# A change to a kernel

A Trainium2 kernel in raw Bass. Each change is traced through the code before it is run; then its result is given, and at the end why.

## The inputs

From the reference program:

~~~python
kernel_name = 'mk_flamingo_gated_d2_seqx_r8_c51c4e'
~~~

The reference program's inputs, by name, type and shape:

~~~text
x: float32 [8, 128, 512]
ctx_4096: float32 [8, 128, 512]
g_xattn: float32 [2]
g_ffn: float32 [2]
L0_xattn_Wq: float32 [512, 4096]
L0_xattn_Wk: float32 [512, 1024]
L0_xattn_Wv: float32 [512, 1024]
L0_xattn_Wo: float32 [4096, 512]
L0_xattn_q_norm_w: float32 [128]
L0_xattn_k_norm_w: float32 [128]
L0_ffn_A: float32 [8, 16, 512]
L0_ffn_B: float32 [8, 512, 16]
L0_ffn_Wr: float32 [8, 512]
L0_ffn_br: float32 [8]
L1_xattn_Wq: float32 [1536, 512]
L1_xattn_Wk: float32 [384, 512]
L1_xattn_Wv: float32 [384, 512]
L1_xattn_Wo: float32 [512, 1536]
L1_ffn_W_gate: float16 [1792, 512]
L1_ffn_W_up: float16 [1792, 512]
L1_ffn_W_down: float16 [512, 1792]
~~~

## The kernel

This version passes the check below. Parts that the changes do not touch are left out, as marked.

~~~python
from contextlib import ExitStack
import concourse.bass as bass
from concourse import mybir
F32 = mybir.dt.float32
F32R = mybir.dt.float32r
F16 = mybir.dt.float16
ALU = mybir.AluOpType
ACT = mybir.ActivationFunctionType
AX = mybir.AxisListType
P = 128
BATCH, SEQ, D = 8, 128, 512
KC = D // P
NT = BATCH
TOK = BATCH * SEQ
NH = 4
# ... lines 16 to 19 left out
EARLY = 2
LN_EPS = 1e-5
RMS_EPS = 1e-6
# ... lines 23 to 26 left out
MT = FF // P
MS, ML = 9, 12
# ... lines 29 to 34 stand in the diff
        self.name, self.groups, self.hd, self.normed, self.gate = name, groups, head_dim, normed, gate
        self.qw = NH * head_dim
        self.kvw = 2 * head_dim
        self.oc = self.qw // P
        self.op = 1 if head_dim == P else 1 + self.oc
        self.tiles = groups * NT
L0 = Layer("a", 8, 128, True, 0)
L1 = Layer("c", 4, 96, False, 1)
class AttentionSems:
    def __init__(self, sem, normed):
# ... lines 45 to 50 stand in the diff
        self.wq_hi = sem("wq_hi")
        self.wq_lo = sem("wq_lo")
        self.wq_lo_rest = sem("wq_lo_rest")
        self.wkv_hi = sem("wkv_hi")
        self.wkv_lo = sem("wkv_lo")
# ... lines 56 to 60 left out
        self.kn_done = sem("kn_done")
        self.kt_done = sem("kt_done")
# ... lines 63 to 74 stand in the diff
        self.sc_done = sem("sc_done")
        self.pa_done = sem("pa_done")
        self.pb_done = sem("pb_done")
        self.turned = [sem(f"turned{i}") for i in range(2)]
        self.cast_done = [sem(f"cast_done{i}") for i in range(2)]
# ... lines 80 to 84 left out
class NormSems:
    def __init__(self, sem):
# ... lines 87 to 91 left out
        self.turned = sem("turned")
        self.hi = sem("hi")
        self.lo = sem("lo")
# ... lines 95 to 100 stand in the diff
def earlier(L, g, b):
    if b == 0 and isinstance(g, int) and g == 0:
        return (L0, L0.groups - 1, NT - 1) if L is L1 else None
    return (L, g, b - 1)
def starts(g, b):
# ... lines 106 to 117 stand in the diff
                              n - 3 if 0 <= n - 3 < NT else None,
                              n - 4 if 0 <= n - 4 < NT else None)
    if is_at(L, g, L1, L1.groups - 1):
        norm = (3, b - 2) if b >= 2 else None
    return norm, lora, second
def build(nc, a):
    with ExitStack() as ctx:
        def sb(name, n, dt=F32):
            return ctx.enter_context(nc.sbuf_tensor(name, [P, n], dt))
        def sem(name):
            return ctx.enter_context(nc.semaphore(name))
# ... lines 129 to 133 left out
        def chunks(ap, n):
            return ap.rearrange("p (k n) -> p k n", k=n)
# ... lines 136 to 150 left out
        qT = [pair(NH * P, NH) for _ in range(2)]
# ... lines 152 to 196 left out
        scratch = sb("scratch", 3072)
        probs = chunks(scratch[:, 0:1024], NH)
        qn = scratch[:, 1024:1536]
        kn = scratch[:, 1536:1792]
        xn = [scratch[:, 1792 + 512 * i:2304 + 512 * i] for i in range(2)]
        lora_act = [scratch[:, 2816 + P * i:2816 + P * (i + 1)] for i in range(2)]
        pieces = sb("pieces", 2 * NH * KV, F16)
        piece = pieces[:, :].rearrange("p (i c h n) -> p i c h n", i=2, c=2, h=2)
# ... lines 205 to 210 stand in the diff
        half_neg = sb("half_neg", NH)
        gates = sb("gates", 4)
        tg = sb("tg", 4)
        tg_lora = sb("tg_lora", 1)
        tg_attn = sb("tg_attn", 2)
        qkw = sb("qkw", 3)
# ... lines 217 to 222 left out
        kvar = sb("kvar", 4)
        kr = sb("kr", 4)
        qsum = sb("qsum", 8)
# ... lines 226 to 232 stand in the diff
        sums_in = sb("sums_in", NH)
        lg = sb("lg", 2 * EXPERTS)
        lmx = sb("lmx", 2)
        lsum = sb("lsum", 2)
        lrs = sb("lrs", 2)
        bank = [ctx.enter_context(nc.psum_tensor(f"bank{i}", [P, 512], F32)) for i in range(8)]
# ... lines 239 to 250 left out
        in_small, in_lora = sem("in_small"), sem("in_lora")
# ... lines 252 to 254 left out
        tanh_done, scalars = sem("tanh_done"), sem("scalars")
        ctx_hi, ctx_lo = sem("ctx_hi"), sem("ctx_lo")
        norm = [NormSems(lambda what, n=n: sem(f"norm{n}_{what}")) for n in range(4)]
        attn = {L.name: AttentionSems(lambda what, L=L: sem(f"{L.name}_{what}"), L.normed) for L in (L0, L1)}
# ... lines 259 to 270 left out
        def load_context(eng, t):
            src = a["ctx_t"].rearrange("(k p) n -> p k n", p=P)
            eng.dma_start(context_slot(t), src[:, :, t * P:(t + 1) * P]).then_inc(in_ctx[t % CS], 16)
# ... lines 274 to 294 left out
        def load_q(eng, L, g, half):
            k = slice(2 * half, 2 * half + 2)
            return eng.dma_start(rawq(L)[:, k, :], q_src(L, g)[:, k, :]).then_inc(attn[L.name].in_q, 16)
# ... lines 298 to 302 left out
        def wait_prior(eng, L, g, b, pick, per):
            if not starts(g, b):
                eng.wait_ge(pick(attn[L.name]), count(g, b, per, 0))
            elif L is L1:
                eng.wait_ge(pick(attn[L0.name]), L0.tiles * per)
# ... lines 308 to 317 left out
        def _(sp):
            x_src = a["x"].rearrange("(t p) d -> p t d", p=P)
            out_dst = a["out"].rearrange("(t p) d -> p t d", p=P)
            def turn(L, n):
                s = attn[L.name]
                for i in range(2):
                    sp.wait_ge(s.pb_done, NH * n + 2 * i + 2)
                    if n > 0:
# ... lines 326 to 331 stand in the diff
            load_q(sp, L0, 0, 0)
            load_q(sp, L0, 0, 1)
            for n, name in enumerate(("g_xattn", "g_ffn")):
                sp.dma_start(gates[:, 2 * n:2 * n + 2], a[name].partition_broadcast(P)).then_inc(in_small, 16)
            for n, name in enumerate(("q_norm_w", "k_norm_w")):
                sp.dma_start(qkw[:, n:n + 1], a[name].rearrange("(p a) -> p a", a=1)).then_inc(in_small, 16)
            sp.dma_start(bias_r[:, :], a["lora_bias"].partition_broadcast(P)).then_inc(in_small, 16)
# ... lines 339 to 353 stand in the diff
            sp.dma_start(out_dst[:, 0:NB, :], xt[:, 0:NB, :]).then_inc(out_done, 16)
            for t in range(NB, NT):
                sp.wait_ge(ff_added, t + 1)
                sp.dma_start(out_dst[:, t, :], xt[:, t, :]).then_inc(out_done, 16)
            sp.wait_ge(out_done, 16 * (1 + NT - NB))
        @block.tensor
        def _(pe):
# ... lines 361 to 375 left out
            def norm_turn(n, t):
# ... lines 377 to 385 left out
            def kv_proj(L, g, b):
# ... lines 387 to 392 left out
                for i, src in enumerate((cT, xT)):
# ... lines 394 to 398 left out
                    for k in range(KC):
                        if tile == 0 and i == 0 and k % 2 == 0:
                            pe.wait_ge(s.wkv_lo, gb * 2 + (k // 2 + 1))
                        last = mm3(out, tile_of(src, k, tile), cols(wkv, k, L.kvw), start=k == 0, stop=k == KC - 1)
                last.then_inc(s.kv_done, 1)
# ... lines 404 to 413 stand in the diff
                    if tile == 0 and k >= 2:
                        pe.wait_ge(s.wq_lo_rest, gb * 2 + (k - 1))
                    last = mm3(bank[6][:, 0:L.qw], tile_of(xT, k, tile), cols(wq, k, L.qw),
                               start=k == 0, stop=k == KC - 1)
                last.then_inc(s.q_done, 1)
# ... lines 419 to 425 left out
            def q_turn(L, g, b):
                s = attn[L.name]
                pe.wait_ge(s.qcp_done, count(g, b, 1, 1))
                for h in range(NH):
                    last = pe.transpose(bank[6][0:L.hd, h * P:(h + 1) * P], qn[:, h * L.hd:(h + 1) * L.hd],
                                        ident[:, :])
                last.then_inc(s.qt_done, 1)
# ... lines 433 to 439 stand in the diff
                               at(qT[b % 2], slice(0, L.hd), h, slice(None)),
                               at(kT[b % 2], slice(0, L.hd), 0, slice(None)), start=True, stop=True)
                    if h % 2:
                        last.then_inc(s.s_done, 1)
# ... lines 444 to 487 left out
            def lora_project_out(t):
                pe.wait_ge(lora_lo, t + 1)
                mm3(bank[2][:, :], at(tT, slice(None), 0, slice(None)),
# ... lines 491 to 497 stand in the diff
                    lora_project(lora)
                if one is not None:
                    scores(*one)
                if second is not None:
                    wait_prior(pe, L, g, b, lambda s: s.olo_done, prev[0].op)
                    norm_turn(2, second)
# ... lines 504 to 511 stand in the diff
                if lora is not None:
                    lora_turn(lora)
                values(L, g, b, second)
                if prev is not None:
# ... lines 516 to 523 stand in the diff
            norm_turn(0, 1)
            awake(10)
# ... lines 526 to 538 stand in the diff
                if m < MS:
                    pe.wait_ge(ff_cast, 2 * m + 2)
# ... lines 541 to 600 left out
        def _(act):
            def copy(out, in_):
                return act.activation(out, in_, ACT.Copy)
            def norm_hi(n, t):
                act.wait_ge(norm[n].turned, t + 1)
                copy(xT[0][:, :, t * P:(t + 1) * P], chunks(bank[norm_bank(n, t)][:, :], KC)
                     ).then_inc(norm[n].hi, 1)
# ... lines 608 to 610 left out
            def kv_evac(L, g, b):
                s, hd = attn[L.name], L.hd
                act.wait_ge(s.kv_done, count(g, b, 1, 1))
                ps = bank[7]
                if L.normed:
                    for i in range(2):
                        act.activation(kn[:, i * hd:(i + 1) * hd], ps[:, i * L.kvw:i * L.kvw + hd], ACT.Square,
                                       accum_out=ksum[:, 2 * (b % 2) + i:2 * (b % 2) + i + 1]
                                       ).then_inc(s.ksq_done, 1)
                copy(v_parts(L, b)[0], chunks(ps[:, 0:2 * L.kvw], 2)[:, :, hd:L.kvw]).then_inc(s.vhi_done, 1)
            def q_evac(L, g, b):
                s, hd = attn[L.name], L.hd
# ... lines 623 to 635 stand in the diff
                out, ps = kT[b % 2][0][0:L.hd, 0, :], bank[7][0:L.hd, 0:KV]
                if L.normed:
                    act.activation(out, ps, ACT.Copy, scale=qkw[:, 2:3]).then_inc(s.khi_done, 1)
                else:
                    copy(out, ps).then_inc(s.khi_done, 1)
            def qt_evac(L, g, b):
                s = attn[L.name]
                act.wait_ge(s.qt_done, count(g, b, 1, 1))
                copy(flat(qT[b % 2][0])[0:L.hd, :], bank[6][0:L.hd, :]).then_inc(s.qthi_done, 1)
            def exps(L, g, b, i):
# ... lines 646 to 654 stand in the diff
                act.wait_ge(s.rs_done, count(g, b, 2, i + 1))
                wait_prior(act, L, g, b, lambda s: s.turned[i], 16)
                for h in range(2):
                    n = 2 * i + h
                    act.activation(piece[:, i, 0, h, :], probs[:, n, :], ACT.Copy, scale=rs[:, n:n + 1]
                                   ).then_inc(s.pa_done, 1)
# ... lines 661 to 667 left out
            def kv_hi(L, g, i):
                s = attn[L.name]
                act.wait_ge(s.in_kv, g * 16 + 16)
                sl = slice(i * 2 * L.kvw, (i + 1) * 2 * L.kvw)
                copy(flat(wkv[0])[:, sl], raw_kv[:, sl]).then_inc(s.wkv_hi, 1)
            def q_hi(L, g, k):
                s = attn[L.name]
                act.wait_ge(s.in_q, g * 32 + 32)
                sl = slice(k * L.qw, (k + 1) * L.qw)
                copy(flat(wq[0])[:, sl], raw_q[:, sl]).then_inc(s.wq_hi, 1)
            def o_hi(L, g, c):
                s = attn[L.name]
                act.wait_ge(s.in_o, g * 32 + 32)
                copy(wo[0][:, c, :], rawo(L)[:, c, :]).then_inc(s.wo_hi, 1)
# ... lines 682 to 685 left out
            def lora_act_hi(t):
                act.wait_ge(lora_turned, t + 1)
                copy(tT[0][:, 0, :], bank[2][:, 0:P]).then_inc(lora_hi, 1)
            def router_exp(t):
                l8 = lg[:, (t % 2) * EXPERTS:(t % 2 + 1) * EXPERTS]
                act.wait_ge(lora_max, t + 1)
                act.activation(l8, l8, ACT.Exp, bias=lmx[:, t % 2:t % 2 + 1],
# ... lines 693 to 700 stand in the diff
                if b == 0 and is_at(L, g, L0, L0.groups - 1):
                    s = attn[L0.name]
                    act.wait_ge(s.wq_lo, L0.groups * 2)
                    act.wait_ge(s.wq_lo_rest, L0.groups * 2)
                    act.wait_ge(s.wkv_lo, L0.groups * 2)
# ... lines 706 to 714 left out
                if two is not None:
                    kv_evac(*two)
# ... lines 717 to 732 stand in the diff
                    exps(*one, 1)
                if new_o and L.oc > 3:
# ... lines 735 to 764 stand in the diff
                if b == 1:
                    act.wait_ge(s.wq_lo, L1.groups * 2)
                    act.wait_ge(s.wq_lo_rest, L1.groups * 2)
# ... lines 768 to 778 left out
            def load_next(L, g, b):
                s = attn[L.name]
                if not isinstance(g, int) or g < L.groups - 1:
                    nl, ng = L, g + 1
                elif L is L0:
                    nl, ng = L1, 0
# ... lines 785 to 799 stand in the diff
            for t in range(EARLY):
                load_context(act, t)
# ... lines 802 to 805 left out
            norm_hi(0, 1)
            context_hi(1)
# ... lines 808 to 830 stand in the diff
                act.wait_ge(ff_gate, n + 1)
                if n >= 2:
                    act.wait_ge(ff_lo, n - 1)
                act.activation(hidden[n % 2], bank[6 if n < 3 else 4 + n % 2][:, :], ACT.Sigmoid).then_inc(ff_sig, 1)
# ... lines 835 to 860 left out
        def _(dve):
            def low(out, in_, hi):
                return dve.tensor_tensor(out, in_, hi.bitcast(F32), ALU.subtract)
            def norm_stats(n, t):
# ... lines 865 to 875 left out
            def norm_scale(n, t):
                dve.wait_ge(norm[n].rstd, t + 1)
                if n in (1, 2) and t >= 1:
                    dve.wait_ge(norm[n].turned, t)
                if n in (0, 3) and t >= 2:
                    dve.wait_ge(norm[n].turned, t - 1)
                dve.tensor_scalar(xn[xn_slot(n, t)], xt[:, t, :], moments[:, 2 * t:2 * t + 1], rstd[:, t:t + 1],
                                  ALU.subtract, ALU.mult).then_inc(norm[n].xn, 1)
            def norm_low(n, t):
                sl = slice(t * P, (t + 1) * P)
                dve.wait_ge(norm[n].hi, t + 1)
                low(xT[1][:, :, sl], chunks(bank[norm_bank(n, t)][:, :], KC), xT[0][:, :, sl]
                    ).then_inc(norm[n].lo, 1)
# ... lines 889 to 892 left out
            def kv_low(L, g, b):
                s, hd = attn[L.name], L.hd
# ... lines 895 to 898 left out
                if L.normed:
                    dve.wait_ge(s.kr_done, count(g, b, 1, 1))
                for i in range(2):
                    out, k_rows = kn[:, i * hd:(i + 1) * hd], ps[:, i * L.kvw:i * L.kvw + hd]
                    if L.normed:
# ... lines 904 to 910 stand in the diff
                ps = bank[7][0:L.hd, 0:KV]
                hi, lo = (w[0:L.hd, 0, :] for w in kT[b % 2])
                if L.normed:
                    dve.scalar_tensor_tensor(lo, ps, qkw[:, 2:3], hi.bitcast(F32),
                                             ALU.mult, ALU.subtract).then_inc(s.klo_done, 1)
                else:
                    low(lo, ps, hi).then_inc(s.klo_done, 1)
            def qt_low(L, g, b):
                s = attn[L.name]
# ... lines 920 to 957 stand in the diff
                    dve.scalar_tensor_tensor(piece[:, i, 1, h, :], probs[:, n, :], rs[:, n:n + 1],
                                             piece[:, i, 0, h, :], ALU.mult, ALU.subtract).then_inc(s.pb_done, 1)
# ... lines 960 to 994 left out
            def q_lo(L, g, k):
                s = attn[L.name]
                sl = slice(k * L.qw, (k + 1) * L.qw)
                dve.wait_ge(s.wq_hi, g * KC + (k + 1))
                low(flat(wq[1])[:, sl], raw_q[:, sl], flat(wq[0])[:, sl]
# ... lines 1000 to 1008 stand in the diff
                    norm_scale(2, second)
# ... lines 1010 to 1022 left out
                if second is not None:
                    norm_low(2, second)
# ... lines 1025 to 1044 stand in the diff
                    norm_low(*beside_norm)
                if prev is not None:
# ... lines 1047 to 1062 stand in the diff
            norm_scale(0, 0)
            norm_scale(0, 1)
            for i in range(2):
                sl = slice(i * 2 * L0.kvw, (i + 1) * 2 * L0.kvw)
                dve.wait_ge(s.wkv_hi, i + 1)
                low(flat(wkv[1])[:, sl], raw_kv[:, sl], flat(wkv[0])[:, sl]).then_inc(s.wkv_lo, 1)
            context_low(0)
            norm_low(0, 0)
            norm_low(0, 1)
            context_low(1)
# ... lines 1073 to 1102 stand in the diff
                dve.wait_ge(ff_sig, n + 1)
                dve.tensor_tensor(hidden[n % 2], bank[6 if n < 3 else 4 + n % 2][:, :], hidden[n % 2], ALU.mult
# ... lines 1105 to 1116 left out
                                         ).then_inc(ff_added, 1)
            g = L1.groups - 1
# ... lines 1119 to 1128 stand in the diff
            hidden_lo(0)
# ... lines 1130 to 1162 left out
        def _(pool):
            def norm_rstd(n, t):
                pool.wait_ge(norm[n].moments, t + 1)
                pool.tensor_scalar(var_e[:, t:t + 1], moments[:, 2 * t + 1:2 * t + 2], LN_EPS, None, ALU.add
                                   ).then_inc(norm[n].vareps, 1)
                pool.wait_ge(norm[n].vareps, t + 1)
                pool.tensor_tensor(rstd[:, t:t + 1], var_e[:, t:t + 1], half_neg[:, 0:1], ALU.pow
                                   ).then_inc(norm[n].rstd, 1)
            def part_low(lo, raw_part, hi):
                return pool.tensor_tensor(lo, raw_part, hi.bitcast(F32), ALU.subtract)
            def kv_lo(L, g, i):
                s = attn[L.name]
                sl = slice(i * 2 * L.kvw, (i + 1) * 2 * L.kvw)
                pool.wait_ge(s.wkv_hi, g * 2 + (i + 1))
                part_low(flat(wkv[1])[:, sl], raw_kv[:, sl], flat(wkv[0])[:, sl]).then_inc(s.wkv_lo, 1)
            def q_lo(L, g, k):
                s = attn[L.name]
                sl = slice(k * L.qw, (k + 1) * L.qw)
                pool.wait_ge(s.wq_hi, g * KC + (k + 1))
                part_low(flat(wq[1])[:, sl], raw_q[:, sl], flat(wq[0])[:, sl]).then_inc(s.wq_lo, 1)
            def o_lo(L, g, c):
                s = attn[L.name]
                pool.wait_ge(s.wo_hi, g * L.oc + (c + 1))
                part_low(wo[1][:, c, :], rawo(L)[:, c, :], wo[0][:, c, :]).then_inc(s.wo_lo, 1)
            def cast_probs(L, g, b, i):
                s = attn[L.name]
                pool.wait_ge(s.turned[i], count(g, b, 16, 16))
                wait_prior(pool, L, g, b, lambda s: s.pv_done, 1)
                for c in range(2):
                    pool.tensor_copy(pT[c].rearrange("p k (h q) -> p h k q", q=P)[:, 2 * i:2 * i + 2],
                                     turned_out[:, i, c]).then_inc(s.cast_done[i], 1)
            def k_norm(L, g, b):
                s = attn[L.name]
                c = slice(2 * (b % 2), 2 * (b % 2) + 2)
                pool.wait_ge(s.ksq_done, count(g, b, 2, 2))
                pool.tensor_tensor(kvar[:, c], ksum[:, c], hd_eps[:, 0:2], ALU.add).then_inc(s.kvar_done, 1)
                pool.wait_ge(s.kvar_done, count(g, b, 1, 1))
                pool.tensor_tensor(kr[:, c], kvar[:, c], half_neg[:, 0:2], ALU.pow).then_inc(s.kr_done, 1)
            def q_norm(L, g, b):
# ... lines 1202 to 1218 stand in the diff
                if second is not None:
                    norm_rstd(2, second)
                if beside_norm is not None:
# ... lines 1222 to 1230 stand in the diff
                    pool.wait_ge(attn[L1.name].kv_done, L1.tiles)
                    for m in range(4):
# ... lines 1233 to 1252 stand in the diff
                    pool.wait_ge(lora_added, NT)
                    m = slice(2 * (b - 3), 2 * (b - 3) + 2)
# ... lines 1255 to 1269 left out
            norm_rstd(0, 1)
            k_norm(L0, 0, 0)
# ... lines 1272 to 1282 stand in the diff
                    for b in range(NT if g < L.groups - 1 or L is L0 else NT - 2):
                        step(L, g, b)
# ... lines 1285 to 1340 left out
~~~

## The check

Each version is built for the chip and then run in the instruction-level simulator with its race detector on. The run must end, and the outputs must be finite and agree with the reference within bounds. A version can fail by a data race, a semaphore race, a deadlock, NaN or inf, wrong values, a read of memory that it has not written, or a refusal by the build. The simulator fills memory that was never written with NaN and refuses most reads of bytes that still belong to an earlier tile.

## Change 1, to the kernel above

~~~diff
--- before.py
+++ after.py
@@ -29,6 +29,7 @@
 MD, ME = 4, 8
 CS = 2
 PSCALE = 2.0 ** 14
+QSCALE = 2.0 ** 15
 SPLIT = 37376
 class Layer:
     def __init__(self, name, groups, head_dim, normed, gate):
@@ -45,6 +46,11 @@
         if normed:
             self.ksq_done, self.kvar_done, self.kr_done, self.qsq_done, self.qvar_done, self.rq_done = (
                 sem(n) for n in ("ksq_done", "kvar_done", "kr_done", "qsq_done", "qvar_done", "rq_done"))
+            self.qa_done, self.qb_done, self.qturned, self.qcast_done = (
+                sem(n) for n in ("qa_done", "qb_done", "qturned", "qcast_done"))
+        else:
+            self.qcp_done, self.qt_done, self.qthi_done, self.qlo_done = (
+                sem(n) for n in ("qcp_done", "qt_done", "qthi_done", "qlo_done"))
         self.in_q = sem("in_q")
         self.in_kv = sem("in_kv")
         self.in_o = sem("in_o")
@@ -63,12 +69,7 @@
         self.khi_done = sem("khi_done")
         self.klo_done = sem("klo_done")
         self.q_done = sem("q_done")
-        self.qcp_done = sem("qcp_done")
-        self.qt_done = sem("qt_done")
-        self.qthi_done = sem("qthi_done")
-        self.qlo_done = sem("qlo_done")
         self.s_done = sem("s_done")
-        self.mx_done = sem("mx_done")
         self.nb_done = sem("nb_done")
         self.exp_done = sem("exp_done")
         self.rs_done = sem("rs_done")
@@ -95,6 +96,8 @@
 def count(g, b, per_tile, more):
     return g * (NT * per_tile) + (b * per_tile + more)
 def later(L, g, b, n):
+    if n < 0:
+        return earlier(L, g, b)
     if isinstance(g, int) and g == L.groups - 1 and b + n >= NT:
         return (L1, 0, b + n - NT) if L is L0 else None
     return (L, g, b + n)
@@ -106,12 +109,10 @@
     return isinstance(g, int) and g * NT + b == 0
 def is_at(L, g, layer, group):
     return L is layer and isinstance(g, int) and g == group
-def high_on_scalar(L, g):
-    return L is L1 or is_at(L, g, L0, L0.groups - 1)
 def beside(L, g, b):
     norm = lora = second = None
-    if is_at(L, g, L0, 0) and b + EARLY + 1 < NT:
-        norm = (0, b + EARLY + 1)
+    if is_at(L, g, L0, 0) and b + EARLY + 2 < NT:
+        norm = (0, b + EARLY + 2)
     if is_at(L, g, L0, L0.groups - 1) or is_at(L, g, L1, 0):
         n = b if L is L0 else NT + b
         norm, lora, second = ((1, n - 2) if 0 <= n - 2 < NT else None,
@@ -205,6 +206,9 @@
         halves = chunks(pieces[:, :], 2)
         turned = sb("turned", 2 * NH * KV, F16)
         turned_in = turned[:, :].rearrange("p (i c q) -> p i c q", i=2, q=P)
+        q_halves = scratch[:, 1024:1536].bitcast(F16)
+        q_piece = q_halves.rearrange("p (c h d) -> p c h d", c=2, h=NH)
+        q_turned = turned[:, 0:2 * NH * P].rearrange("p (n q) -> p n q", q=P)
         turned_out = turned[:, :].rearrange("p (i c h k q) -> p i c h k q", i=2, c=2, h=2, k=2)
         hidden = [craw[:, HALF * i:HALF * (i + 1)] for i in range(2)]
         ident = sb("ident", P)
@@ -226,7 +230,6 @@
         qvar = sb("qvar", 8)
         rq = sb("rq", 8)
         hd_eps = sb("hd_eps", 4)
-        mx = sb("mx", NH)
         nb = sb("nb", NH)
         sums = sb("sums", NH)
         rs = sb("rs", NH)
@@ -326,6 +329,8 @@
                         sp.wait_ge(s.cast_done[i], 2 * n)
                     elif L is L1:
                         sp.wait_ge(attn[L0.name].cast_done[i], 2 * L0.tiles)
+                    if i == 0 and L is L0:
+                        sp.wait_ge(s.qcast_done, 2 * min(n + 2, L0.tiles))
                     sp.dma_start_transpose(turned_in[:, i], halves[:, i, :]).then_inc(s.turned[i], 16)
             sp.dma_start(xt[:, 0:EARLY, :], x_src[:, 0:EARLY, :]).then_inc(in_x, 16)
             load_kv(sp, L0, 0)
@@ -339,15 +344,28 @@
             sp.dma_start(xt[:, EARLY:NT, :], x_src[:, EARLY:NT, :]).then_inc(in_x_rest, 16)
             load_o(sp, L0, 0, 0)
             load_o(sp, L0, 0, 1)
-            for t in range(CS, EARLY + 3):
+            def turn_q(n):
+                s = attn[L0.name]
+                sp.wait_ge(s.qb_done, NH * n + NH)
+                if n >= 2:
+                    sp.wait_ge(s.cast_done[0], 2 * (n - 1))
+                elif n == 1:
+                    sp.wait_ge(s.qcast_done, 2)
+                sp.dma_start_transpose(q_turned, q_halves).then_inc(s.qturned, 16)
+            def next_context(t):
                 sp.wait_ge(ctx_lo, t - CS + 1)
                 load_context(sp, t)
+            next_context(2)
+            next_context(3)
+            turn_q(0)
+            next_context(4)
+            turn_q(1)
             for n in range(L0.tiles):
                 turn(L0, n)
-                t = n + EARLY + 3
-                if EARLY + 3 <= t < NT:
-                    sp.wait_ge(ctx_lo, t - CS + 1)
-                    load_context(sp, t)
+                if n + 2 < L0.tiles:
+                    turn_q(n + 2)
+                if n + 5 < NT:
+                    next_context(n + 5)
             for n in range(L1.tiles):
                 turn(L1, n)
             sp.wait_ge(ff_added, NB)
@@ -404,10 +422,17 @@
             def q_proj(L, g, b):
                 s = attn[L.name]
                 gb, tile = g + b // NT, b % NT
-                if b > 0 or not isinstance(g, int) or g > 0:
+                if L is L0:
+                    if not starts(g, b):
+                        pe.wait_ge(s.qb_done, count(g, b, NH, 0))
+                elif starts(g, b):
+                    pe.wait_ge(attn[L0.name].qb_done, NH * L0.tiles)
+                else:
                     pe.wait_ge(s.qlo_done, count(g, b, 1, 0))
-                elif L is L1:
-                    pe.wait_ge(attn[L0.name].qlo_done, L0.tiles)
+                if is_at(L, g, L0, 0) and b < NT:
+                    pe.wait_ge(norm[0].lo, tile + 1)
+                if is_at(L, g, L1, 0) and b < NT:
+                    pe.wait_ge(norm[2].lo, tile + 1)
                 for k in range(KC):
                     if tile == 0 and k < 2:
                         pe.wait_ge(s.wq_lo, gb * 2 + (k + 1))
@@ -433,7 +458,10 @@
             def scores(L, g, b):
                 s = attn[L.name]
                 pe.wait_ge(s.klo_done, count(g, b, 1, 1))
-                pe.wait_ge(s.qlo_done, count(g, b, 1, 1))
+                if L is L0:
+                    pe.wait_ge(s.qcast_done, count(g, b, 2, 2))
+                else:
+                    pe.wait_ge(s.qlo_done, count(g, b, 1, 1))
                 wait_prior(pe, L, g, b, lambda s: s.exp_done, NH)
                 for h in range(NH):
                     last = mm3(bank[h // 2][:, (h % 2) * KV:(h % 2 + 1) * KV],
@@ -491,7 +519,7 @@
                     at(lb, slice(None), 0, slice(None)), start=True, stop=True).then_inc(lora_out, 1)
             def step(L, g, b):
                 beside_norm, lora, second = beside(L, g, b)
-                one, two, prev = later(L, g, b, 1), later(L, g, b, 2), earlier(L, g, b)
+                one, two, three, prev = (later(L, g, b, n) for n in (1, 2, 3, -1))
                 if two is not None:
                     kv_proj(*two)
                 if lora is not None:
@@ -504,8 +532,9 @@
                 if beside_norm is not None and beside_norm[0] == 1:
                     wait_prior(pe, *prev, lambda s: s.yadd_done, 1)
                     norm_turn(*beside_norm)
+                if three is not None:
+                    q_proj(*three)
                 if two is not None:
-                    q_proj(*two)
                     k_turn(*two)
                 if beside_norm is not None and beside_norm[0] != 1:
                     norm_turn(*beside_norm)
@@ -516,8 +545,8 @@
                     project(*prev, beside_norm)
                 if lora is not None:
                     lora_project_out(lora)
-                if two is not None:
-                    q_turn(*two)
+                if three is not None and three[0] is L1:
+                    q_turn(*three)
             pe.wait_ge(consts, 4)
             awake(22)
             norm_turn(0, 0)
@@ -526,13 +555,13 @@
             kv_proj(L0, 0, 0)
             q_proj(L0, 0, 0)
             k_turn(L0, 0, 0)
-            q_turn(L0, 0, 0)
-            scores(L0, 0, 0)
             norm_turn(0, 2)
             kv_proj(L0, 0, 1)
             q_proj(L0, 0, 1)
             k_turn(L0, 0, 1)
-            q_turn(L0, 0, 1)
+            norm_turn(0, 3)
+            q_proj(L0, 0, 2)
+            scores(L0, 0, 0)
             def gate_up(n):
                 half, m = divmod(n, MT)
                 toks = slice(half * HALF, (half + 1) * HALF)
@@ -623,13 +652,21 @@
                 act.wait_ge(s.q_done, count(g, b, 1, 1))
                 copy(qn[:, 0:L.qw], bank[6][:, 0:L.qw]).then_inc(s.qcp_done, 1)
             def q_squares(L, g, b):
-                s, hd = attn[L.name], L.hd
-                if L.normed:
-                    act.wait_ge(s.qcp_done, count(g, b, 1, 1))
-                    for h in range(NH):
-                        act.activation(bank[3][:, h * hd:(h + 1) * hd], qn[:, h * hd:(h + 1) * hd], ACT.Square,
-                                       accum_out=qsum[:, NH * (b % 2) + h:NH * (b % 2) + h + 1]
-                                       ).then_inc(s.qsq_done, 1)
+                s = attn[L.name]
+                act.wait_ge(s.q_done, count(g, b, 1, 1))
+                for h in range(NH):
+                    act.activation(bank[3][:, h * P:(h + 1) * P], bank[6][:, h * P:(h + 1) * P], ACT.Square,
+                                   accum_out=qsum[:, NH * (b % 2) + h:NH * (b % 2) + h + 1]
+                                   ).then_inc(s.qsq_done, 1)
+            def q_high(L, g, b):
+                s = attn[L.name]
+                act.wait_ge(s.rq_done, count(g, b, 1, 1))
+                if not starts(g, b):
+                    act.wait_ge(s.qturned, count(g, b, 16, 0))
+                for h in range(NH):
+                    r = NH * (b % 2) + h
+                    act.activation(q_piece[:, 0, h, :], bank[6][:, h * P:(h + 1) * P], ACT.Copy,
+                                   scale=rq[:, r:r + 1]).then_inc(s.qa_done, 1)
             def k_evac(L, g, b):
                 s = attn[L.name]
                 act.wait_ge(s.kt_done, count(g, b, 1, 1))
@@ -646,9 +683,8 @@
                 s = attn[L.name]
                 act.wait_ge(s.nb_done, count(g, b, 2, i + 1))
                 for h in (2 * i, 2 * i + 1):
-                    scale = rq[:, NH * (b % 2) + h:NH * (b % 2) + h + 1] if L.normed else float(L.hd) ** -0.5
                     act.activation(probs[:, h, :], bank[h // 2][:, (h % 2) * KV:(h % 2 + 1) * KV], ACT.Exp,
-                                   bias=nb[:, h:h + 1], scale=scale,
+                                   bias=nb[:, h:h + 1],
                                    accum_out=sums[:, h:h + 1]).then_inc(s.exp_done, 1)
             def probs_high(L, g, b, i):
                 s = attn[L.name]
@@ -693,8 +729,9 @@
                                accum_out=lsum[:, t % 2:t % 2 + 1]).then_inc(lora_exp, 1)
             def step(L, g, b):
                 beside_norm, lora, second = beside(L, g, b)
-                one, two = later(L, g, b, 1), later(L, g, b, 2)
-                new_kvq = later(L, g, NT - 1, 1) if b == NT - 3 else None
+                one, two, three = (later(L, g, b, n) for n in (1, 2, 3))
+                new_kv = later(L, g, NT - 1, 1) if b == NT - 3 else None
+                new_q = later(L, g, NT - 1, 1) if b == NT - 4 else None
                 new_o = b == 1 and not is_at(L, g, L0, 0)
                 def group_of(n):
                     return n[0], n[1] + n[2] // NT
@@ -717,16 +754,16 @@
                 load_next(L, g, b)
                 if lora is not None:
                     router_exp(lora)
-                if new_kvq is not None:
-                    kv_hi(*group_of(new_kvq), 0)
+                if new_kv is not None:
+                    kv_hi(*group_of(new_kv), 0)
                 if one is not None:
                     exps(*one, 0)
                 if second is not None:
                     norm_hi(2, second)
                 if beside_norm is not None and beside_norm[0] == 1:
                     norm_hi(*beside_norm)
-                if new_kvq is not None:
-                    kv_hi(*group_of(new_kvq), 1)
+                if new_kv is not None:
+                    kv_hi(*group_of(new_kv), 1)
                 if new_o:
                     o_hi(L, g, 2)
                 if one is not None:
@@ -735,30 +772,36 @@
                     o_hi(L, g, 3)
                 if is_at(L, g, L0, 0) and b + EARLY + 1 < NT:
                     context_hi(b + EARLY + 1)
-                high = one is not None and high_on_scalar(one[0], one[1])
-                if high:
+                if one is not None:
                     probs_high(*one, 0)
-                if two is not None:
-                    q_evac(*two)
-                if two is not None:
-                    k_evac(*two)
-                if high:
-                    probs_high(*one, 1)
+                if three is not None and three[0] is L0:
+                    if one is not None:
+                        probs_high(*one, 1)
+                    if two is not None:
+                        k_evac(*two)
+                    q_squares(*three)
+                else:
+                    if three is not None:
+                        q_evac(*three)
+                    if two is not None:
+                        k_evac(*two)
+                    if one is not None:
+                        probs_high(*one, 1)
                 if beside_norm is not None and beside_norm[0] != 1:
                     norm_hi(*beside_norm)
                 if lora is not None:
                     lora_act_hi(lora)
-                if two is not None:
-                    q_squares(*two)
-                if new_kvq is not None:
-                    q_hi(*group_of(new_kvq), 0)
-                    q_hi(*group_of(new_kvq), 1)
-                if two is not None:
-                    qt_evac(*two)
+                if three is not None and three[0] is L0:
+                    q_high(*three)
+                if new_q is not None:
+                    q_hi(*group_of(new_q), 0)
+                    q_hi(*group_of(new_q), 1)
+                if three is not None and three[0] is L1:
+                    qt_evac(*three)
                 o_evac(L, g, b)
-                if new_kvq is not None:
-                    q_hi(*group_of(new_kvq), 2)
-                    q_hi(*group_of(new_kvq), 3)
+                if new_q is not None:
+                    q_hi(*group_of(new_q), 2)
+                    q_hi(*group_of(new_q), 3)
             gate_src, up_src = (a[n].rearrange("(k p) n -> p k n", p=P) for n in ("gate_t", "up_t"))
             def load_staged(b):
                 s = attn[L1.name]
@@ -785,15 +828,15 @@
                 else:
                     load_staged(b)
                     return
-                if b == 2:
-                    act.wait_ge(s.wkv_lo, g * 2 + 2)
+                if b in (2, 3):
+                    act.wait_ge(s.wq_lo, g * 2 + 2)
+                    act.wait_ge(s.wq_lo_rest, g * 2 + 2)
                     if nl is not L:
                         act.wait_ge(lw_lo, 2)
+                    load_q(act, nl, ng, b - 2)
+                if b == 4:
+                    act.wait_ge(s.wkv_lo, g * 2 + 2)
                     load_kv(act, nl, ng)
-                if b in (3, 4):
-                    act.wait_ge(s.wq_lo, g * 2 + 2)
-                    act.wait_ge(s.wq_lo_rest, g * 2 + 2)
-                    load_q(act, nl, ng, b - 3)
                 if b in (5, 6):
                     act.wait_ge(s.wo_lo, g * L.oc + L.oc)
                     load_o(act, nl, ng, b - 5)
@@ -808,23 +851,26 @@
             for k in range(KC):
                 q_hi(L0, 0, k)
             kv_evac(L0, 0, 0)
-            q_evac(L0, 0, 0)
+            q_squares(L0, 0, 0)
             k_evac(L0, 0, 0)
-            q_squares(L0, 0, 0)
-            qt_evac(L0, 0, 0)
+            q_high(L0, 0, 0)
             context_hi(2)
             norm_hi(0, 2)
+            kv_evac(L0, 0, 1)
+            q_squares(L0, 0, 1)
+            k_evac(L0, 0, 1)
+            norm_hi(0, 3)
+            q_high(L0, 0, 1)
+            act.wait_ge(in_small, 80)
+            act.activation(tg[:, :], gates[:, :], ACT.Tanh).then_inc(tanh_done, 1)
+            q_squares(L0, 0, 2)
+            q_high(L0, 0, 2)
+            for c in range(L0.oc):
+                o_hi(L0, 0, c)
             exps(L0, 0, 0, 0)
             exps(L0, 0, 0, 1)
-            kv_evac(L0, 0, 1)
-            for c in range(L0.oc):
-                o_hi(L0, 0, c)
-            q_evac(L0, 0, 1)
-            act.wait_ge(in_small, 80)
-            act.activation(tg[:, :], gates[:, :], ACT.Tanh).then_inc(tanh_done, 1)
-            k_evac(L0, 0, 1)
-            q_squares(L0, 0, 1)
-            qt_evac(L0, 0, 1)
+            probs_high(L0, 0, 0, 0)
+            probs_high(L0, 0, 0, 1)
             layer(act, L0, step)
             layer(act, L1, step)
             def sigmoid(n):
@@ -904,7 +950,7 @@
                         dve.tensor_scalar(out, k_rows, kr[:, 2 * (b % 2) + i:2 * (b % 2) + i + 1], None,
                                           ALU.mult).then_inc(s.kn_done, 1)
                     else:
-                        dve.tensor_copy(out, k_rows).then_inc(s.kn_done, 1)
+                        dve.tensor_scalar(out, k_rows, float(hd) ** -0.5, None, ALU.mult).then_inc(s.kn_done, 1)
             def k_low(L, g, b):
                 s = attn[L.name]
                 dve.wait_ge(s.khi_done, count(g, b, 1, 1))
@@ -920,38 +966,28 @@
                 dve.wait_ge(s.qthi_done, count(g, b, 1, 1))
                 low(flat(qT[b % 2][1])[0:L.hd, :], bank[6][0:L.hd, :], flat(qT[b % 2][0])[0:L.hd, :]
                     ).then_inc(s.qlo_done, 1)
+            def q_low(L, g, b):
+                s = attn[L.name]
+                for h in range(NH):
+                    r = NH * (b % 2) + h
+                    dve.wait_ge(s.qa_done, count(g, b, NH, h + 1))
+                    dve.scalar_tensor_tensor(q_piece[:, 1, h, :], bank[6][:, h * P:(h + 1) * P], rq[:, r:r + 1],
+                                             q_piece[:, 0, h, :], ALU.mult, ALU.subtract).then_inc(s.qb_done, 1)
             def row_max(L, g, b, i):
                 s = attn[L.name]
-                pr = slice(2 * i, 2 * i + 2)
                 dve.wait_ge(s.s_done, count(g, b, 2, i + 1))
-                dve.tensor_reduce(mx[:, pr], chunks(bank[i][:, :], 2), AX.X, ALU.max).then_inc(s.mx_done, 1)
-                dve.wait_ge(s.mx_done, count(g, b, 2, i + 1))
-                if L.normed:
-                    r = NH * (b % 2) + 2 * i
-                    dve.wait_ge(s.rq_done, count(g, b, 1, 1))
-                    dve.scalar_tensor_tensor(nb[:, pr], mx[:, pr], -1.0, rq[:, r:r + 2], ALU.mult,
-                                             ALU.mult).then_inc(s.nb_done, 1)
-                else:
-                    dve.tensor_scalar(nb[:, pr], mx[:, pr], -float(L.hd) ** -0.5, None, ALU.mult
-                                      ).then_inc(s.nb_done, 1)
-            def split_probs(L, g, b, i):
+                dve.tensor_reduce(nb[:, 2 * i:2 * i + 2], chunks(bank[i][:, :], 2), AX.X, ALU.max, negate=True
+                                  ).then_inc(s.nb_done, 1)
+            def rows_inverse(L, g, b, i):
                 s = attn[L.name]
                 pr = slice(2 * i, 2 * i + 2)
                 dve.wait_ge(s.exp_done, count(g, b, NH, 2 * i + 2))
                 dve.tensor_scalar(sums_in[:, pr], sums[:, pr], 1.0 / PSCALE, None, ALU.mult).then_inc(s.sc_done, 1)
                 dve.wait_ge(s.sc_done, count(g, b, 2, i + 1))
                 dve.reciprocal(rs[:, pr], sums_in[:, pr]).then_inc(s.rs_done, 1)
-                if not high_on_scalar(L, g):
-                    dve.wait_ge(s.rs_done, count(g, b, 2, i + 1))
-                    wait_prior(dve, L, g, b, lambda s: s.turned[i], 16)
-                    for h in range(2):
-                        n = 2 * i + h
-                        dve.tensor_scalar(piece[:, i, 0, h, :], probs[:, n, :], rs[:, n:n + 1], None, ALU.mult
-                                          ).then_inc(s.pa_done, 1)
             def probs_low(L, g, b, i):
                 s = attn[L.name]
-                if high_on_scalar(L, g):
-                    dve.wait_ge(s.rs_done, count(g, b, 2, i + 1))
+                dve.wait_ge(s.rs_done, count(g, b, 2, i + 1))
                 for h in range(2):
                     n = 2 * i + h
                     dve.wait_ge(s.pa_done, count(g, b, NH, n + 1))
@@ -1000,9 +1036,9 @@
                     ).then_inc(s.wq_lo if k < 2 else s.wq_lo_rest, 1)
             def step(L, g, b):
                 beside_norm, lora, second = beside(L, g, b)
-                one, two, prev = later(L, g, b, 1), later(L, g, b, 2), earlier(L, g, b)
+                one, two, three, prev = (later(L, g, b, n) for n in (1, 2, 3, -1))
                 next_norm = beside(*one)[0]
-                new_kvq = later(L, g, NT - 1, 1) if b == NT - 3 else None
+                new_q = later(L, g, NT - 1, 1) if b == NT - 4 else None
                 if lora is not None:
                     router_logits(lora)
                 if second is not None:
@@ -1025,20 +1061,22 @@
                 if beside_norm is not None and beside_norm[0] == 1:
                     norm_low(*beside_norm)
                 if one is not None:
-                    split_probs(*one, 0)
-                    if not high_on_scalar(one[0], one[1]):
-                        probs_low(*one, 0)
-                        if two is not None:
-                            k_low(*two)
-                    split_probs(*one, 1)
+                    rows_inverse(*one, 0)
+                    rows_inverse(*one, 1)
                 if is_at(L, g, L0, 0) and b + EARLY + 1 < NT:
                     context_low(b + EARLY + 1)
                 if one is not None:
-                    if high_on_scalar(one[0], one[1]):
-                        probs_low(*one, 0)
-                        if two is not None:
-                            k_low(*two)
-                    probs_low(*one, 1)
+                    probs_low(*one, 0)
+                if three is not None and three[0] is L0:
+                    if one is not None:
+                        probs_low(*one, 1)
+                    if two is not None:
+                        k_low(*two)
+                else:
+                    if two is not None:
+                        k_low(*two)
+                    if one is not None:
+                        probs_low(*one, 1)
                 if lora is not None:
                     lora_low(lora)
                 if beside_norm is not None and beside_norm[0] != 1:
@@ -1047,16 +1085,18 @@
                     y_add(*prev)
                 if lora is not None:
                     lora_add(lora)
-                if two is not None:
-                    qt_low(*two)
+                if three is not None and three[0] is L0:
+                    q_low(*three)
+                if three is not None and three[0] is L1:
+                    qt_low(*three)
                 if next_norm is not None:
                     norm_stats(*next_norm)
                 if lora is not None:
                     norm_stats(2, lora)
                 o_low(L, g, b)
-                if new_kvq is not None:
-                    q_lo(new_kvq[0], new_kvq[1] + new_kvq[2] // NT, 2)
-                    q_lo(new_kvq[0], new_kvq[1] + new_kvq[2] // NT, 3)
+                if new_q is not None:
+                    q_lo(new_q[0], new_q[1] + new_q[2] // NT, 2)
+                    q_lo(new_q[0], new_q[1] + new_q[2] // NT, 3)
             s = attn[L0.name]
             norm_stats(0, 0)
             norm_stats(0, 1)
@@ -1073,30 +1113,34 @@
             for k in range(KC):
                 q_lo(L0, 0, k)
             dve.wait_ge(in_small, 80)
-            dve.scalar_tensor_tensor(qkw[:, 2:3], qkw[:, 0:1], float(L0.hd) ** 0.5, qkw[:, 1:2], ALU.mult, ALU.mult
+            dve.scalar_tensor_tensor(qkw[:, 2:3], qkw[:, 0:1], float(L0.hd) ** 0.5 / QSCALE, qkw[:, 1:2], ALU.mult, ALU.mult
                                      ).then_inc(scalars, 1)
             dve.wait_ge(scalars, 1)
             kv_low(L0, 0, 0)
+            norm_stats(0, 2)
             k_low(L0, 0, 0)
-            norm_stats(0, 2)
-            qt_low(L0, 0, 0)
             norm_scale(0, 2)
-            row_max(L0, 0, 0, 0)
+            q_low(L0, 0, 0)
             context_low(2)
-            row_max(L0, 0, 0, 1)
+            norm_stats(0, 3)
             norm_low(0, 2)
-            split_probs(L0, 0, 0, 0)
-            probs_low(L0, 0, 0, 0)
-            split_probs(L0, 0, 0, 1)
-            probs_low(L0, 0, 0, 1)
             kv_low(L0, 0, 1)
+            norm_scale(0, 3)
             k_low(L0, 0, 1)
+            q_low(L0, 0, 1)
+            norm_low(0, 3)
             dve.wait_ge(tanh_done, 1)
             dve.tensor_scalar(tg_lora[:, :], tg[:, 2:3], LORA_GAIN, None, ALU.mult).then_inc(scalars, 1)
             dve.tensor_scalar(tg_attn[:, :], tg[:, 0:2], 1.0 / PSCALE, None, ALU.mult).then_inc(scalars, 1)
-            qt_low(L0, 0, 1)
+            q_low(L0, 0, 2)
+            row_max(L0, 0, 0, 0)
+            row_max(L0, 0, 0, 1)
+            rows_inverse(L0, 0, 0, 0)
+            rows_inverse(L0, 0, 0, 1)
+            probs_low(L0, 0, 0, 0)
+            probs_low(L0, 0, 0, 1)
             dve.wait_ge(scalars, 3)
-            norm_stats(0, EARLY + 1)
+            norm_stats(0, EARLY + 2)
             layer(dve, L0, step)
             layer(dve, L1, step)
             def gated(n):
@@ -1119,10 +1163,10 @@
             row_max(L1, g, NT - 1, 0)
             row_max(L1, g, NT - 1, 1)
             norm_scale(3, NT - 4)
-            split_probs(L1, g, NT - 1, 0)
+            rows_inverse(L1, g, NT - 1, 0)
             gated(0)
             hide(0)
-            split_probs(L1, g, NT - 1, 1)
+            rows_inverse(L1, g, NT - 1, 1)
             probs_low(L1, g, NT - 1, 0)
             probs_low(L1, g, NT - 1, 1)
             norm_low(3, NT - 4)
@@ -1202,17 +1246,27 @@
                 s = attn[L.name]
                 c = slice(NH * (b % 2), NH * (b % 2) + NH)
                 pool.wait_ge(s.qsq_done, count(g, b, NH, NH))
-                pool.tensor_tensor(qvar[:, c], qsum[:, c], hd_eps[:, :], ALU.add).then_inc(s.qvar_done, 1)
+                pool.tensor_scalar(qvar[:, c], qsum[:, c], QSCALE ** -2, RMS_EPS * L0.hd * QSCALE ** -2, ALU.mult,
+                                   ALU.add).then_inc(s.qvar_done, 1)
                 pool.wait_ge(s.qvar_done, count(g, b, 1, 1))
                 pool.tensor_tensor(rq[:, c], qvar[:, c], half_neg[:, 0:NH], ALU.pow).then_inc(s.rq_done, 1)
+            def cast_q(L, g, b):
+                s = attn[L.name]
+                n = g * NT + b
+                pool.wait_ge(s.qturned, 16 * (n + 1))
+                if n >= 2:
+                    pool.wait_ge(s.s_done, 2 * (n - 1))
+                for c in range(2):
+                    pool.tensor_copy(qT[n % 2][c], q_turned[:, c * NH:(c + 1) * NH, :]).then_inc(s.qcast_done, 1)
             def lora_weight_lo():
                 for i, (r, w, n) in enumerate(((raw_q, lw, KC * LW), (raw_kv, lb, D))):
                     pool.wait_ge(lw_hi, i + 1)
                     part_low(flat(w[1]), r[:, 0:n], flat(w[0])).then_inc(lw_lo, 1)
             def step(L, g, b):
                 beside_norm, lora, second = beside(L, g, b)
-                one, two = later(L, g, b, 1), later(L, g, b, 2)
-                new_kvq = later(L, g, NT - 1, 1) if b == NT - 3 else None
+                one, two, three = (later(L, g, b, n) for n in (1, 2, 3))
+                new_kv = later(L, g, NT - 1, 1) if b == NT - 3 else None
+                new_q = later(L, g, NT - 1, 1) if b == NT - 4 else None
                 new_o = b == 1 and not is_at(L, g, L0, 0)
                 def group_of(n):
                     return n[0], n[1] + n[2] // NT
@@ -1222,9 +1276,10 @@
                     norm_rstd(*beside_norm)
                 if new_o:
                     o_lo(L, g, 0)
-                if two is not None and two[0].normed:
+                cast_probs(L, g, b, 1)
+                if two is not None and two[0] is L0:
                     k_norm(*two)
-                cast_probs(L, g, b, 1)
+                    cast_q(*two)
                 load_down_first(L, g, b)
                 if is_at(L, g, L1, L1.groups - 1) and b == NT - 3:
                     pool.wait_ge(in_ff[0], 96)
@@ -1233,20 +1288,20 @@
                         cast_ff(m)
                 if is_at(L, g, L0, L0.groups - 1) and b == 1:
                     lora_weight_lo()
-                if new_kvq is not None:
-                    kv_lo(*group_of(new_kvq), 0)
-                    kv_lo(*group_of(new_kvq), 1)
+                if new_kv is not None:
+                    kv_lo(*group_of(new_kv), 0)
+                    kv_lo(*group_of(new_kv), 1)
                 if new_o:
                     for c in range(1, L.oc):
                         o_lo(L, g, c)
-                if two is not None and two[0].normed:
-                    q_norm(*two)
-                if new_kvq is not None:
-                    q_lo(*group_of(new_kvq), 0)
+                if three is not None and three[0] is L0:
+                    q_norm(*three)
+                if new_q is not None:
+                    q_lo(*group_of(new_q), 0)
                 if one is not None:
                     cast_probs(*one, 0)
-                if new_kvq is not None:
-                    q_lo(*group_of(new_kvq), 1)
+                if new_q is not None:
+                    q_lo(*group_of(new_q), 1)
             gate_src, up_src = (a[n].rearrange("(k p) n -> p k n", p=P) for n in ("gate_t", "up_t"))
             def load_down_first(L, g, b):
                 if is_at(L, g, L1, 1) and b in (3, 4):
@@ -1272,11 +1327,13 @@
             q_norm(L0, 0, 0)
             norm_rstd(0, 2)
             k_norm(L0, 0, 1)
-            o_lo(L0, 0, 0)
-            o_lo(L0, 0, 1)
+            norm_rstd(0, 3)
+            cast_q(L0, 0, 0)
             q_norm(L0, 0, 1)
-            o_lo(L0, 0, 2)
-            o_lo(L0, 0, 3)
+            q_norm(L0, 0, 2)
+            cast_q(L0, 0, 1)
+            for c in range(L0.oc):
+                o_lo(L0, 0, c)
             cast_probs(L0, 0, 0, 0)
             for L in (L0, L1):
                 for g in range(L.groups):
~~~

### Trace

1. Hunks in order.
- `QSCALE = 2**15` is added.
- The L0 semaphores become `qa_done, qb_done, qturned, qcast_done`. The `qcp/qt/qthi/qlo` semaphores move to the un-normed layer, and `mx_done` goes.
- `later` accepts -1. `high_on_scalar` goes. `beside` norms one tile further ahead.
- `q_halves` and `q_piece` are F16 views of `scratch[:, 1024:1536]`, the bytes of `qn`. `q_turned` covers the first half of `turned`. `mx` goes.
- SP: `turn` gains a `qcast_done` wait, and `turn_q` and `next_context` are added.
- PE: `q_proj` gets new waits and runs three tiles ahead. `scores` waits on the cast. `q_turn` runs for L1 only. The prologue is reordered.
- ACT: `q_squares` reads bank 6. `q_high` is added. `exps` loses its scale. The step order and weight loads move.
- DVE: `q_low`, a negated max, `rows_inverse`, a scale on L1's k rows, and `qkw` divided by `QSCALE`.
- Pool: `q_norm` rescaled, `cast_q` added, the order moved.

2. Do the values keep their size? `rq` is (qsum·2^-30 + eps·128·2^-30)^-0.5, that is 2^15/sqrt(qsum + eps·128). A q element times that is at most 32768, below the F16 maximum of 65504. The factor leaves through `float(L0.hd) ** 0.5 / QSCALE`. Scores then carry the whole scale, so `bias=nb` with a negated max and no `scale` agrees. For L1 the `float(hd) ** -0.5` moved into `kn`, which also agrees.

3. Are removed names still wanted? `mx` had `row_max` as its printed reader, and that is rewritten. `L0.qlo_done` was read in `q_proj` and `scores`, and both are replaced. L1 still owns `qcp_done`, which `q_evac` and `q_turn` use.

4. Is `q_turned` safe inside `turned`? For n=0, `turn_q(0)` finds fresh space. For n=1 it waits `qcast_done >= 2`, so tile 0 is cast. `turn(L0, 0)` on i=0 waits `qcast_done >= 4`, so tile 1 is cast. `turn_q(2)` waits `cast_done[0] >= 2`, so tile 0's probabilities were copied out. At n=63 it waits 124, which covers tile 61. `turn(L0, 62)` waits `2 * min(64, 64)` = 128, which covers tile 63. Each reuse closes on such a wait.

5. `qT` parity: `cast_q` for n=2 waits `s_done >= 2`, so both score groups of tile 0 are done. The L1 write to `qT[0]` in `qt_evac(L1,0,0)` follows `q_turn`, which PE issues after `scores` of tile 62. MATMULs complete in program order, so this closes.

6. Does the prologue stall? PE's `q_proj(0,2)` needs `qb_done >= 8`, from DVE's `q_low(0,1)`. That needs ACT's `q_high(0,1)`, which needs `qturned >= 16` from `turn_q(0)`, after `next_context(3)` with `ctx_lo >= 2`. `turn_q(1)` needs `ctx_lo >= 3`, and `context_low(2)` comes after `q_low(0,0)` and needs nothing later. Pool's `q_norm(0,2)` needs `q_squares(0,2)`, whose inputs precede it. No cycle appears. In a middle step n, `q_high(n+3)` needs `turn_q(n+2)`. That needs tile n's first cast, from pool step n-1. This is also free.

7. Is bank 6 read by two engines at once? ACT's `q_high` loops over four heads, reading `bank[6][:, h * P:(h + 1) * P]`, and each increments `qa_done`. DVE's `q_low` does `dve.wait_ge(s.qa_done, count(g, b, NH, h + 1))` and then reads the same bank. For tile 0, `qa_done = 1` releases DVE on head 0 while ACT goes on to head 1. The ACT loop has no wait between heads. Both read all 128 partitions of bank 6 with nothing ordering head 1 on ACT against head 0 on DVE. The Trainium skill's PSUM page states that two different engines on one bank and quadrant collide, ScalarE read with VectorE read and disjoint columns included. The other printed pairs either wait for the other engine's whole read (`k_low` on `khi_done`, `exps` on `nb_done`) or use separate banks (`row_max(1)` on bank 1 beside `exps(0)` on bank 0). This is a collision in every L0 tile by the chip's rule.

8. The bytes of `q_halves` at the layer change. Inside L0, `q_high` protects the DMA's read by `act.wait_ge(s.qturned, count(g, b, 16, 0))`. L1 writes the same bytes through `copy(qn[:, 0:L.qw], bank[6][:, 0:L.qw])`. `q_evac` waits only for `q_done`. At step (L0, 7, 5) `three` is (L1, 0, 0), so ACT calls `q_evac(L1,0,0)`. The last reader is `turn_q(63)`.

9. Does any chain order `turn_q(63)` before that write? `q_proj(L1,0,0)` waits `attn[L0.name].qb_done >= 256`, which means `q_low` has finished, not the transpose. `norm[2].lo >= 1` is DVE work from step 4. In step 5 PE's `scores` handles tile 62 and needs `qcast_done >= 126`, which is tile 62 only. On ACT, `probs_high(62, 0)` waits `turned[0] >= 62 * 16`, the transpose of tile 61, issued before `turn_q(63)`. The first waits that imply tile 63 are `cast_q` in pool step 5 and SP's `turn(L0, 62)`. Pool's printed `norm_rstd` and `k_norm` calls in that step run before `cast_q`, so they carry nothing from it.

10. Parts of `kv_proj` and of the ACT step's head are left out, and a wait there is not guessed at. On the printed lines the DMA read of `q_halves` and the ACT write of `qn` are unordered. The time allowed is also short: `cast_probs(61, 0)` releases both the transpose and the pool work that PE's norm turns await.

11. Remaining places. `q_squares` writes bank 3 earlier than before, and bank 3's other users are partly in left-out lines. L0's `q_proj` on bank 6 waits `qb_done` for all heads, and each `q_low` head follows the matching `qa_done`, so both readers finished. L1's second `q_proj` waits `qlo_done`. The q weight loads wait `wq_lo` and `wq_lo_rest`, filled by steps already past.

12. Weighing. Deadlock and value faults found no support. Two unordered accesses stand: ACT and DVE reading bank 6 together from the first L0 tiles, and ACT overwriting `qn` while the last q transpose may still read it. Both are of the same kind. The first is met earliest if the detector counts reads against reads; otherwise the second is met at the layer change. The forecast is a race report.

Verdict before the run: it fails with a data race (chance of passing: 17 in 100).

### Result

The version failed with a data race.

~~~text
PsumBankConflict: PSUM bank conflict (core 0): DVE READ(bank6) and the earlier Activation READ(bank6) both use PSUM bank 6, partitions 0-31, and nothing orders them: the earlier instruction is Activation instruction #24 and engine DVE is only synchronized with Activation instructions through #21.
Prior Instruction I-6300 : ACT Activation out=[dt.float16@scratch_set+2432:[[6144, 128], [1, 128]]] in=[dt.float32@bank6_set+384:[[512, 128], [1, 128]], 0, dt.float32@rq_set+3:[[8, 128], [1, 1]], 0] func=ActivationFunctionType.Copy  update:S[a_qa_done]++1
Current Instruction I-8510 : DVE TensorScalarPtr wait:S[a_qa_done]>=1 out=[dt.float16@scratch_set+2560:[[6144, 128], [1, 128]]] in=[dt.float32@bank6_set:[[512, 128], [1, 128]], dt.float32@rq_set:[[8, 128], [1, 1]], dt.float16@scratch_set+2048:[[6144, 128], [1, 128]]] op0=AluOpType.mult reverse0=False op1=AluOpType.subtract reverse1=False apply_transpose=False is_tensor_scalar_addr=False is_scalar_tensor_tensor=True is_tensor_tensor_scan=False negate_second_output=False  update:S[a_qb_done]++1
~~~

## Trying a fix

Step 7 found it: Activation instruction #24 is `q_high(L0, 0, 0)` reading head 3, while `q_low` runs on `a_qa_done` >= 1, knowing ACT only through #21. `q_low` must wait for all heads. Steps 8 and 9's `qn` overwrite needs L0's last `qturned` in `q_evac`.

~~~diff
--- before.py
+++ after.py
@@ -651,4 +651,6 @@
                 s, hd = attn[L.name], L.hd
                 act.wait_ge(s.q_done, count(g, b, 1, 1))
+                if starts(g, b):
+                    act.wait_ge(attn[L0.name].qturned, 16 * L0.tiles)
                 copy(qn[:, 0:L.qw], bank[6][:, 0:L.qw]).then_inc(s.qcp_done, 1)
             def q_squares(L, g, b):
@@ -969,7 +971,7 @@
             def q_low(L, g, b):
                 s = attn[L.name]
+                dve.wait_ge(s.qa_done, count(g, b, NH, NH))
                 for h in range(NH):
                     r = NH * (b % 2) + h
-                    dve.wait_ge(s.qa_done, count(g, b, NH, h + 1))
                     dve.scalar_tensor_tensor(q_piece[:, 1, h, :], bank[6][:, h * P:(h + 1) * P], rq[:, r:r + 1],
                                              q_piece[:, 0, h, :], ALU.mult, ALU.subtract).then_inc(s.qb_done, 1)
~~~

With `qa_done` at NH per tile, every ACT read of bank 6 has ended before DVE reads it. The second wait counts 64 transposes; `turn_q(63)` needs only work of the step before `q_evac(L1, 0, 0)`, so no cycle arises. The open risk is bank 3, which `q_squares` now writes earlier and whose other users stand in left-out lines, and any race there that the first message hid. Chance of passing: 62 in 100.

The patched version passed the check.

The pass confirms that the two waits together leave no report and no deadlock; the patched version was not run on a chip. Waiting for `NH` counts of `qa_done` cures the bank 6 fault and gives up the overlap of `q_low`'s early heads with `q_high`'s later ones. The `qturned` wait in `q_evac` closes the gap that the printed lines show, but no run tested it alone, so its need is not proven.

## Why change 1 failed

The deciding rule is from the Trainium skill's PSUM page: ScalarE and VectorE may not access one bank and quadrant at once, even when both only read and their columns differ. Before the change, one ACT copy in `q_evac` emptied bank 6, the squares were taken from `qn`, and `qt_low` waited for `qthi_done`, so no ACT read ran beside DVE's.

On a chip, reads that overlap in time raise `PSUM_COLLISION`, status 1004, and mostly return wrong data. Not run on a chip.

The trace in hindsight. The forecast was right. Step 7 decided it, with the correct engines, bank and wait. It named head 1 on ACT as unordered with head 0 on DVE; the checker reported head 3, which is equally unordered.

Steps 8 and 9 suspected the `qn` write in `q_evac` against the last q transpose. The failing run stopped before that point, and the patched version already carries a wait there, so no run shows that fault. Step 10 left the head of the ACT step unseen and said so.

The result settles step 12's doubt whether the detector counts reads against reads: for one PSUM bank it does. Step 11 left bank 3 open; the patched version passed with `q_squares` where the change put it, so the check finds no fault there.

To carry over. When two of TensorE, ScalarE and VectorE use one PSUM bank and quadrant, check that every access of one is ordered before or after every access of the other, even if both only read and their columns differ. A semaphore step per piece does not give that order when the first engine goes on to its next piece without waiting for the second.
